# A change to a kernel

A Trainium2 kernel in Tile for eight cores. Each change is traced through the code before it is run; then its result is given, and at the end why.

## The inputs

From the reference program:

~~~python
kernel_name = 'mk_sandwich_d1_jaxref_r8_28a12d'
~~~

The reference program's inputs, by name, type and shape, before any split over the cores:

~~~text
L0_attn_x: bfloat16 [8, 512, 128]
L0_attn_ln_g: bfloat16 [128]
L0_attn_ln_b: bfloat16 [128]
L0_attn_W_in: bfloat16 [128, 512]
L0_attn_conv_w: bfloat16 [256, 1, 4]
L0_attn_conv_b: bfloat16 [256]
L0_attn_W_xp: bfloat16 [256, 40]
L0_attn_W_dt: bfloat16 [8, 256]
L0_attn_dt_bias: bfloat16 [256]
L0_attn_A_log: bfloat16 [256, 16]
L0_attn_D_skip: bfloat16 [256]
L0_attn_W_out: bfloat16 [256, 128]
L0_ffn_W_router: bfloat16 [128, 8]
L0_ffn_b_router: bfloat16 [8]
L0_ffn_W1: bfloat16 [8, 128, 512]
L0_ffn_b1: bfloat16 [8, 512]
L0_ffn_W2: bfloat16 [8, 512, 128]
L0_ffn_b2: bfloat16 [8, 128]
~~~

## The kernel

This version passes the check below. Lines that stand in the diff are not repeated here, as marked.

~~~python
import concourse.bass as bass
from concourse import mybir
dt = mybir.dt
F32, F32R, BF, FH = dt.float32, dt.float32r, dt.bfloat16, dt.float16
ACT = mybir.ActivationFunctionType
OP = mybir.AluOpType
ET = mybir.EngineType
BIG = 1e20
EPS = 1e-5
NCH = 4
T = 128
LNEXP = "natural_log_exp_and_others"
def input_shard_spec():
    return {"L0_attn_x": (("core_a", "core_b", "hbm"), None, None)}
def kernel(tc, ins, outs):
    nc = tc.nc
    out = outs[0]
    x = ins["L0_attn_x"]
    V, S, G, PE = nc.vector, nc.scalar, nc.gpsimd, nc.tensor
    with (
        tc.sbuf_pool(name="w", bufs=1) as wp,
# ... lines 22 to 27 stand in the diff
    ):
# ... lines 29 to 57 stand in the diff
        wrl = wp.tile([128, 8], BF, name="wrl")
        brt = wp.tile([1, 8], BF, name="brt")
        w2 = wp.tile([128, 32, 128], BF, name="w2")
        b2 = wp.tile([1, 1024], BF, name="b2")
        def load_ffn():
            nc.sync.dma_start(out=w1[:], in_=ins["L0_ffn_W1"].rearrange("e i f -> i e f"))
            nc.sync.dma_start(
                out=w1l[:],
                in_=ins["L0_ffn_W1"][:, 127:128, :].rearrange("e i f -> i e f").broadcast_to([128, 8, 512]),
            )
            nc.sync.dma_start(out=wr[:], in_=ins["L0_ffn_W_router"][:, :])
            nc.sync.dma_start(out=wrl[:], in_=ins["L0_ffn_W_router"][127:128, :].broadcast_to([128, 8]))
# ... lines 70 to 81 stand in the diff
        V.memset(xnT[:, 0:3].bitcast(F32), 0.0)
        wxr = wp.tile([128, 2, 128], F32R, name="wxr")
        V.memset(wxr[:].bitcast(F32), 0.0)
        epsc = wp.tile([128, 2], F32, name="epsc")
        V.memset(epsc[:, 0:1], EPS)
        V.memset(epsc[:, 1:2], EPS * EPS)
        onesr = wp.tile([1, 128], F32R, name="onesr")
# ... lines 89 to 103 stand in the diff
            S.activation(l[:], var_ap, ACT.Ln, bias=epsc[:, b:b + 1], scale=scale)
# ... lines 105 to 211 stand in the diff
                PE.transpose(ps[:, h, :], du[:, h, tsl(c)], ident[:])
# ... lines 213 to 256 stand in the diff
                nc.sync.dma_start(out=w1[127:128, :, :], in_=ins["L0_ffn_b1"].rearrange("(o e) f -> o e f", o=1))
        def wr_prep():
            V.tensor_tensor(wrf[:], wr[:], wrl[:], op=OP.subtract)
# ... lines 260 to 266 stand in the diff
            c, j = divmod(s, 8)
            return c, j // 4, j % 4
        def mm_a(s):
            c, h, g = sg(s)
            ps = bank("a", bufs=2)
            for j in range(4):
# ... lines 273 to 279 stand in the diff
            c, h, g = sg(s)
            ps = bank("b", bufs=2)
            PE.matmul(ps[:], lhsT=duT[c][:, h, :], rhs=dBt[c][:, g * 4:g * 4 + 4, :].rearrange("p n t -> p (n t)"), start=True, stop=(c == 0))
# ... lines 283 to 304 stand in the diff
            if h == 0 and g == 0:
                PY[c] = bank("y", [128, 2, T])
            for j in range(4):
                PE.matmul(PY[c][:, h, :], lhsT=id16[:], rhs=Q[s][:, j, :], start=(g == 0 and j == 0), stop=False)
            if g == 3:
                PE.matmul(PY[c][:, h, :], lhsT=dD[:, h, :], rhs=xc[:, h, tsl(c)], start=False, stop=True)
        P = [dict() for _ in range(NCH)]
        def stats(src):
            s6 = cp.tile([128, 6], F32, name="s6")
            V.bn_stats(s6[:], src)
            s2 = cp.tile([128, 2], F32, name="s2")
            V.bn_aggr(s2[:], s6[:])
            r = cp.tile([128, 1], F32, name="r")
            rstd(r[:], s2[:, 1:2], 1)
            return s2, r
        def p_yz(c):
            yz = cp.tile([128, 2, T], F32R, name="yz")
            V.tensor_tensor(yz[:], PY[c][:], sz[:, :, tsl(c)], op=OP.mult)
            P[c]["yz"] = yz
        def p_out(c):
            ps = bank("m", [128, 128])
            for h in range(2):
                PE.matmul(ps[:], lhsT=P[c]["yz"][:, h, :], rhs=wo[:, h, :], start=(h == 0), stop=False)
            PE.matmul(ps[:], lhsT=identb[:], rhs=xn0[:, c, :], start=False, stop=True)
            P[c]["o"] = ps
        def p_ln3(c):
            P[c]["s3"] = stats(P[c]["o"][:])
        def p_x1(c):
# ... lines 333 to 341 stand in the diff
            V.memset(xf[:, 127:128], 1.0)
            V.tensor_scalar(xf[:, 0:127], P[c]["x1"][:, 0:127], s2[:, 0:1], r[:], op0=OP.subtract, op1=OP.mult)
            P[c]["xf"] = xf
        def p_xt(c):
            ps = bank("m", [128, 128])
            PE.transpose(ps[:], P[c]["xf"][:], ident[:])
            xfb = cp.tile([128, 128], BF, name="xfb")
            S.activation(xfb[:], ps[:], ACT.Copy)
            xfT = cp.tile([128, 128], F32, name="xfT")
            V.tensor_copy(xfT[:], ps[:])
            P[c]["xfb"], P[c]["xfT"] = xfb, xfT
        def p_lg(c):
            ps = bank("m", [128, 8])
            PE.matmul(ps[:], lhsT=P[c]["xfT"][:], rhs=wrf[:], start=True, stop=True)
            P[c]["lgp"] = ps
        def p_r1(c):
            lg = cp.tile([128, 8], F32, name="lg")
            V.tensor_copy(lg[:], P[c]["lgp"][:])
            m8 = cp.tile([128, 8], F32, name="m8")
            V.max(m8[:], lg[:])
            nm = cp.tile([128, 1], F32, name="nm")
            V.tensor_scalar(nm[:], m8[:, 0:1], -1.0, None, op0=OP.mult)
            el = cp.tile([128, 8], F32, name="el")
            S.activation(el[:], lg[:], ACT.Exp, bias=nm[:])
            P[c]["r"] = (lg, m8, el)
        def p_r2(c):
            lg, m8, el = P[c]["r"]
            em = cp.tile([128, 8], F32, name="em")
            sm = cp.tile([128, 1], F32, name="sm")
            V.scalar_tensor_tensor(em[:], lg[:], m8[:, 1:2], el[:], op0=OP.is_ge, op1=OP.mult, accum_out=sm[:])
            ri = cp.tile([128, 1], F32, name="ri")
            V.reciprocal(ri[:], sm[:])
            wt = cp.tile([128, 8], F32, name="wt")
            V.tensor_scalar(wt[:], em[:], ri[:], None, op0=OP.mult)
            dW = cp.tile([128, 8, 128], BF, name="dW")
            P[c]["wt"], P[c]["dW"] = wt, dW
        def p_dw(c, g):
            sel(P[c]["dW"][:, g * 4:g * 4 + 4], P[c]["wt"][:, g * 4:g * 4 + 4].unsqueeze(2).broadcast_to([128, 4, 128]), 4)
        def p_l1(c, e, tag="h", eng="S"):
            ps = bank(tag, [128, 4, 128], bufs=2 if tag in "ab" else 1)
            for f in range(4):
                PE.matmul(ps[:, f, :], lhsT=w1[:, e, f * 128:(f + 1) * 128], rhs=P[c]["xfb"][:], start=True, stop=True)
            hr = sp.tile([128, 4, 128], BF, name="hr")
            if eng == "S":
                S.activation(hr[:], ps[:], ACT.Relu)
            else:
                V.tensor_scalar(hr[:], ps[:], 0.0, None, op0=OP.max)
            P[c]["hr", e] = hr
        def p_l2(c, e):
            eh, e4 = divmod(e, 4)
            if e4 == 0:
                ps = bank("e", [128, 4, 128])
                P[c]["E", eh] = ps
                PE.matmul(ps[:].rearrange("p e d -> p (e d)"), lhsT=onesb[:], rhs=b2[:, eh * 512:(eh + 1) * 512], start=True, stop=False)
            ps = P[c]["E", eh]
            for f in range(4):
                PE.matmul(ps[:, e4, :], lhsT=P[c]["hr", e][:, f, :], rhs=w2[:, e * 4 + f, :], start=False, stop=(f == 3 and e4 == 3))
        def p_ye(c, eh):
            if eh == 0:
                P[c]["ye"] = cp.tile([128, 8, 128], BF, name="ye")
            S.activation(P[c]["ye"][:, eh * 4:eh * 4 + 4, :], P[c]["E", eh][:], ACT.Copy)
        def p_cmb(c):
            ps = bank("m", [128, 128])
# ... lines 405 to 464 stand in the diff
                    at(sl + 9 + e, p_l2, c, e)
                    if e % 4 == 3:
                        at(sl + 9 + e, p_ye, c, e // 4)
                at(sl + 7, p_r1, c)
                at(sl + 8, p_r2, c)
# ... lines 470 to 480 stand in the diff
            if s + 2 < NS:
# ... lines 482 to 492 stand in the diff
        mine = outb[:].rearrange("p c d -> p (c d)")
        with tc.collective(replica_groups=[list(range(8))], shared_outs=[every[:]], sems=1) as cc:
            (recv,) = cc.sems
            cc.remote_dma_broadcast_einops(every[:], mine, remote_sem=recv, repeat="R p f -> S p R f")
            cc.wait_inc(recv, 16, acquire=[every[:]])
        nc.sync.dma_start(
            out=out.rearrange("b (c p) d -> p b c d", p=128),
            in_=every[:].rearrange("p b (c d) -> p b c d", d=128),
        )
~~~

## The check

Each version is built for the chip and then run in the instruction-level simulator with its race detector on. The run must end, and the outputs must be finite and agree with the reference within bounds. A version can fail by a data race, a semaphore race, a deadlock, NaN or inf, wrong values, a read of memory that it has not written, or a refusal by the build. The simulator fills memory that was never written with NaN and refuses most reads of bytes that still belong to an earlier tile. Tile gives a tile its slot at its first write; tiles of one tag take their slots in the order in which the code first writes them, while other ready work may be reordered; a deadlock over slots is found when the kernel is built.

## Change 1, to the kernel above

~~~diff
--- before.py
+++ after.py
@@ -22,6 +22,7 @@
         tc.sbuf_pool(name="f", bufs=1) as fp,
         tc.sbuf_pool(name="ch", bufs=2) as cp,
         tc.sbuf_pool(name="sc", bufs=3) as sp,
+        tc.sbuf_pool(name="ac", bufs=5) as ap_,
         tc.psum_pool(name="ps", bufs=1) as pp,
         tc.tile_pool(name="dr", bufs=1, space=bass.MemoryType.DRAM) as dp,
         tc.manual_schedule(engines={ET.PE, ET.Activation, ET.DVE, ET.Pool}),
@@ -29,29 +30,41 @@
         def bank(tag, shape=(128, 512), dtype=F32, bufs=1):
             return pp.tile(list(shape), dtype, name="ps_" + tag, tag=tag, bufs=bufs)
         x_sb = fp.tile([128, NCH, 128], BF, name="x_sb")
-        nc.sync.dma_start(out=x_sb[:], in_=x[0].rearrange("(c p) d -> p c d", p=128))
+        xv = x[0].rearrange("(c p) d -> p c d", p=128)
+        nc.sync.dma_start(out=x_sb[:, 0, :], in_=xv[:, 0, :])
         win = wp.tile([128, 512], BF, name="win")
-        nc.scalar.dma_start(out=win[:], in_=ins["L0_attn_W_in"][:, :])
+        nc.sync.dma_start(out=win[:], in_=ins["L0_attn_W_in"][:, :])
         cwr = wp.tile([128, 1024], BF, name="cwr")
         nc.sync.dma_start(
             out=cwr[:],
             in_=ins["L0_attn_conv_w"].rearrange("d o k -> o (d k)").broadcast_to([128, 1024]),
         )
-        rows = wp.tile([6, 128], BF, name="rows")
-        nc.scalar.dma_start(out=rows[4:6, :], in_=ins["L0_attn_D_skip"].rearrange("(h p) -> h p", p=128))
-        nc.sync.dma_start(out=rows[2:3, :], in_=ins["L0_attn_ln_g"].rearrange("(h p) -> h p", p=128))
-        nc.sync.dma_start(out=rows[3:4, :], in_=ins["L0_attn_ln_b"].rearrange("(h p) -> h p", p=128))
-        nc.sync.dma_start(out=rows[0:2, :], in_=ins["L0_attn_conv_b"].rearrange("(h p) -> h p", p=128))
+        alog = wp.tile([128, 2, 16], BF, name="alog")
+        nc.sync.dma_start(out=alog[:], in_=ins["L0_attn_A_log"].rearrange("(h p) n -> p h n", p=128))
         wxp = wp.tile([128, 2, 40], BF, name="wxp")
         nc.sync.dma_start(out=wxp[:], in_=ins["L0_attn_W_xp"].rearrange("(h p) n -> p h n", p=128))
         wdt = wp.tile([8, 256], BF, name="wdt")
         nc.sync.dma_start(out=wdt[:], in_=ins["L0_attn_W_dt"][:, :])
-        dtrow = wp.tile([1, 256], BF, name="dtrow")
-        nc.sync.dma_start(out=dtrow[:], in_=ins["L0_attn_dt_bias"].rearrange("(o d) -> o d", o=1))
-        alog = wp.tile([128, 2, 16], BF, name="alog")
-        nc.sync.dma_start(out=alog[:], in_=ins["L0_attn_A_log"].rearrange("(h p) n -> p h n", p=128))
-        wout = wp.tile([128, 2, 128], BF, name="wout")
-        nc.scalar.dma_start(out=wout[:], in_=ins["L0_attn_W_out"].rearrange("(h p) n -> p h n", p=128))
+        nc.sync.dma_start(out=x_sb[:, 1:NCH, :], in_=xv[:, 1:NCH, :])
+        onesf = wp.tile([128, 128], F32, name="onesf")
+        G.memset(onesf[:], 1.0)
+        ident = wp.tile([128, 128], F32, name="ident")
+        def sel(out_ap, in_ap, n):
+            G.affine_select(
+                out=out_ap, in_=in_ap,
+                pattern=[[0, n], [-1, 128]] if n > 1 else [[-1, 128]],
+                compare_op=OP.is_equal, fill=0.0, base=0, channel_multiplier=1,
+            )
+        vec = wp.tile([128, 6], F32, name="vec")
+        convb, lng, lnb, dsk = vec[:, 0:2], vec[:, 2:3], vec[:, 3:4], vec[:, 4:6]
+        nc.gpsimd.dma_start(out=lng, in_=ins["L0_attn_ln_g"].rearrange("(p o) -> p o", o=1))
+        nc.gpsimd.dma_start(out=lnb, in_=ins["L0_attn_ln_b"].rearrange("(p o) -> p o", o=1))
+        sel(ident[:], onesf[:], 1)
+        nc.gpsimd.dma_start(out=convb, in_=ins["L0_attn_conv_b"].rearrange("(h p) -> p h", p=128))
+        identb = wp.tile([128, 128], BF, name="identb")
+        G.tensor_copy(identb[:], ident[:])
+        dtr = wp.tile([1, 256], F32R, name="dtr")
+        nc.gpsimd.dma_start(out=dtr[:], in_=ins["L0_attn_dt_bias"].rearrange("(o d) -> o d", o=1))
         w1 = wp.tile([128, 8, 512], BF, name="w1")
         w1l = wp.tile([128, 8, 512], BF, name="w1l")
         wr = wp.tile([128, 8], BF, name="wr")
@@ -70,12 +83,6 @@
             nc.sync.dma_start(out=brt[:], in_=ins["L0_ffn_b_router"].rearrange("(o e) -> o e", o=1))
             nc.sync.dma_start(out=w2[:], in_=ins["L0_ffn_W2"].rearrange("e (f p) d -> p (e f) d", p=128))
             nc.sync.dma_start(out=b2[:], in_=ins["L0_ffn_b2"].rearrange("(o e) d -> o (e d)", o=1))
-        def sel(out_ap, in_ap, n):
-            G.affine_select(
-                out=out_ap, in_=in_ap,
-                pattern=[[0, n], [-1, 128]] if n > 1 else [[-1, 128]],
-                compare_op=OP.is_equal, fill=0.0, base=0, channel_multiplier=1,
-            )
         wz0 = wp.tile([128, 512], BF, name="wz0")
         V.memset(wz0[:], 0.0)
         xnT = fp.tile([128, 3 + 512], F32R, name="xnT")
@@ -89,15 +96,14 @@
         V.memset(onesr[:].bitcast(F32), 1.0)
         onesb = wp.tile([1, 128], BF, name="onesb")
         V.memset(onesb[:], 1.0)
-        onesf = wp.tile([128, 128], F32, name="onesf")
-        G.memset(onesf[:], 1.0)
-        ident = wp.tile([128, 128], F32, name="ident")
-        sel(ident[:], onesf[:], 1)
-        identb = wp.tile([128, 128], BF, name="identb")
-        G.tensor_copy(identb[:], ident[:])
+        dbf = fp.tile([128, 2, 512], BF, name="dbf")
+        for h in range(2):
+            V.memset(dbf[:, h].rearrange("p (c t) -> p c t", t=T)[:, :, 0], BIG)
         pw = bank("h")
-        for i in range(9):
-            PE.matmul(pw[:], lhsT=wz0[:, 0:128], rhs=wz0[:], start=True, stop=True)
+        def warm(n):
+            for i in range(n):
+                PE.matmul(pw[:], lhsT=wz0[:, 0:128], rhs=wz0[:], start=True, stop=True)
+        warm(8)
         S.preload_act_table_set(LNEXP)
         def rstd(out_ap, var_ap, w, scale=1.0, b=0):
             l = cp.tile([128, w], F32, name="lnv", tag=f"lnv{w}")
@@ -105,107 +111,207 @@
             S.activation(out_ap, l[:], ACT.Exp, scale=-0.5)
         st = fp.tile([128, NCH, 6], F32, name="st")
         mv = fp.tile([128, NCH, 2], F32, name="mv")
-        for c in range(NCH):
-            V.bn_stats(st[:, c, :], x_sb[:, c, :])
-        for c in range(NCH):
-            V.bn_aggr(mv[:, c, :], st[:, c, :])
         rr = fp.tile([128, NCH], F32, name="rr")
         r1 = fp.tile([128, NCH], F32, name="r1")
-        rstd(rr[:], mv[:, :, 1], NCH, scale=1.0 + EPS, b=1)
+        xh = fp.tile([128, NCH, 128], F32, name="xh")
         wf = wp.tile([128, 4, 256], F32R, name="wf")
         cwv = cwr[:].rearrange("p (d k) -> p k d", k=4)
-        for k in range(4):
-            G.tensor_tensor(wf[:, k, :], win[:, 0:256], cwv[:, k, :], op=OP.mult)
         wz = wp.tile([128, 256], F32R, name="wz")
-        V.tensor_copy(wz[:], win[:, 256:512])
-        xh = fp.tile([128, NCH, 128], F32, name="xh")
-        psx = bank("a", bufs=2)
-        for c in range(NCH):
-            V.tensor_scalar(xh[:, c, :], x_sb[:, c, :], mv[:, c, 0:1], rr[:, c:c + 1], op0=OP.subtract, op1=OP.mult)
-        psv = bank("m", [128, 6], BF)
-        PE.transpose(psv[:], rows[:], identb[0:6, 0:6])
-        vec = wp.tile([128, 6], F32, name="vec")
-        V.tensor_copy(vec[:], psv[:])
-        convb, lng, lnb, dsk = vec[:, 0:2], vec[:, 2:3], vec[:, 3:4], vec[:, 4:6]
-        for c in range(NCH):
-            PE.transpose(psx[:, c * 128:(c + 1) * 128], xh[:, c, :], ident[:])
-        V.tensor_scalar(xnT[:, 3:515], psx[:], lng, lnb, op0=OP.mult, op1=OP.add)
-        rstd(r1[:], mv[:, :, 1], NCH)
         ea = wp.tile([128, 2, 16], F32, name="ea")
+        sz = fp.tile([128, 2, 512], F32, name="sz")
+        xc = fp.tile([128, 2, 512], F32R, name="xc")
+        def fold(eng, k):
+            eng.tensor_tensor(wf[:, k, :], win[:, 0:256], cwv[:, k, :], op=OP.mult)
+        def norm(eng, c):
+            eng.tensor_scalar(xh[:, c, :], x_sb[:, c, :], mv[:, c, 0:1], rr[:, c:c + 1], op0=OP.subtract, op1=OP.mult)
+        V.bn_stats(st[:, 0, :], x_sb[:, 0, :])
+        V.bn_aggr(mv[:, 0, :], st[:, 0, :])
+        rstd(rr[:, 0:1], mv[:, 0, 1:2], 1, scale=1.0 + EPS, b=1)
         S.activation(ea[:], alog[:], ACT.Exp)
         S.preload_act_table_set("silu_and_others")
-        sz = fp.tile([128, 2, 512], F32, name="sz")
-        xc = fp.tile([128, 2, 512], F32R, name="xc")
-        for h in range(2):
-            ps = bank("b", bufs=2)
-            PE.matmul(ps[:], lhsT=wz[:, h * 128:(h + 1) * 128], rhs=xnT[:, 3:515], start=True, stop=True)
-            S.activation(sz[:, h, :], ps[:], ACT.Silu)
-            ps = bank("a", bufs=2)
-            for k in range(4):
-                PE.matmul(ps[:], lhsT=wf[:, k, h * 128:(h + 1) * 128], rhs=xnT[:, k:k + 512], start=(k == 0), stop=(k == 3))
-            S.activation(xc[:, h, :], ps[:], ACT.Silu, bias=convb[:, h:h + 1])
+        fold(G, 2)
+        norm(V, 0)
+        psx0 = bank("a", [128, 128], bufs=2)
+        PE.transpose(psx0[:], xh[:, 0, :], ident[:])
+        pst = bank("m", [8, 256], BF)
+        for h in range(2):
+            PE.transpose(pst[:, h * 128:(h + 1) * 128], wxp[:, h, 0:8], identb[:])
+        warm(2)
+        fold(V, 0)
+        V.tensor_scalar(xnT[:, 3:131], psx0[:], lng, lnb, op0=OP.mult, op1=OP.add)
+        fold(G, 3)
+        fold(V, 1)
         wxt = wp.tile([8, 256], BF, name="wxt")
-        pst = bank("m", [8, 256], BF)
-        for h in range(2):
-            PE.transpose(pst[:, h * 128:(h + 1) * 128], wxp[:, h, 0:8], identb[:])
-        V.tensor_copy(wxt[:], pst[:])
+        S.activation(wxt[:], pst[:], ACT.Copy)
+        psc = bank("y")
+        for h in range(2):
+            PE.matmul(psc[:, h * 256:(h + 1) * 256], lhsT=wxt[:, h * 128:(h + 1) * 128], rhs=wdt[:], start=True, stop=True)
         wc = wp.tile([128, 2, 256], F32R, name="wc")
-        psc = bank("y")
-        for h in range(2):
-            PE.matmul(psc[:, h * 256:(h + 1) * 256], lhsT=wxt[:, h * 128:(h + 1) * 128], rhs=wdt[:], start=True, stop=True)
-        V.tensor_copy(wc[:].rearrange("p h d -> p (h d)"), psc[:])
-        dtr = wp.tile([1, 256], F32R, name="dtr")
-        V.tensor_copy(dtr[:], dtrow[:])
         V.tensor_copy(wxr[:, :, 0:16], wxp[:, :, 24:40])
         V.tensor_copy(wxr[:, :, 16:32], wxp[:, :, 8:24])
+        S.activation(wc[:].rearrange("p h d -> p (h d)"), psc[:], ACT.Copy)
+        psk0 = bank("b", [128, 2, 128], bufs=2)
+        for h in range(2):
+            for k in range(4):
+                PE.matmul(psk0[:, h, :], lhsT=wf[:, k, h * 128:(h + 1) * 128], rhs=xnT[:, k:k + 128], start=(k == 0), stop=(k == 3))
+            S.activation(xc[:, h, 0:128], psk0[:, h, :], ACT.Silu, bias=convb[:, h:h + 1])
         S.preload_act_table_set(LNEXP)
-        id16 = wp.tile([128, 128], FH, name="id16")
-        G.tensor_scalar(id16[:], ident[:], 16.0, None, op0=OP.mult)
         dA = wp.tile([128, 2, 16, 128], BF, name="dA")
         def dA_piece(h, g):
             sel(dA[:, h, g * 4:g * 4 + 4], ea[:, h, g * 4:g * 4 + 4].unsqueeze(2).broadcast_to([128, 4, 128]), 4)
         dA_piece(0, 0)
         dA_piece(0, 1)
-        dA_piece(0, 2)
-        dD = wp.tile([128, 2, 128], F32R, name="dD")
-        wo = wp.tile([128, 2, 128], F32R, name="wo")
+        for c in range(1, NCH):
+            V.bn_stats(st[:, c, :], x_sb[:, c, :])
+        for c in range(1, NCH):
+            V.bn_aggr(mv[:, c, :], st[:, c, :])
         delta = fp.tile([128, 2, 512], F32, name="delta")
         du = fp.tile([128, 2, 512], F32, name="du")
-        dbf = fp.tile([128, 2, 512], BF, name="dbf")
         a0 = fp.tile([128, NCH, 2, 16], F32, name="a0")
         duT = [None] * NCH
         pst8 = {}
+        ct = fp.tile([16, 512], FH, name="ct")
+        cd = [dp.tile([1, 16, T], FH, name=f"cd{c}") for c in range(NCH)]
+        bT = fp.tile([128, NCH, 16], F32, name="bT")
+        dBt, crep = {}, {}
         def tsl(c):
             return slice(c * T, (c + 1) * T)
-        def pre_a(c, tag):
+        def mm_p(c, tag):
             ps = bank(tag, [128, 2, T])
             for h in range(2):
                 for k in range(2):
                     PE.matmul(ps[:, h, :], lhsT=wc[:, k, h * 128:(h + 1) * 128], rhs=xc[:, k, tsl(c)], start=(k == 0), stop=False)
                 PE.matmul(ps[:, h, :], lhsT=dtr[0:1, h * 128:(h + 1) * 128], rhs=onesr[:], start=False, stop=True)
+            return ps
+        def mm_c(lo, hi, tag):
+            ps = bank(tag, [128, 512])
+            n = hi - lo
+            for k in range(2):
+                PE.matmul(ps[:, 0:n], lhsT=wxr[:, k, :], rhs=xc[:, k, lo:hi], start=(k == 0), stop=(k == 1))
+            return ps
+        def mm_bt(c0, c1, tag):
+            ps = bank(tag, [128, NCH, 16])
+            for c in range(c0, c1):
+                for k in range(2):
+                    PE.matmul(ps[:, c, :], lhsT=xc[:, k, tsl(c)], rhs=wxr[:, k, 16:32], start=(k == 0), stop=(k == 1))
+            return ps
+        def dB_piece(c, g):
+            if g == 0:
+                dBt[c] = cp.tile([128, 16, 128], F32R, name="dB")
+            sel(dBt[c][:, g * 4:g * 4 + 4], bT[:, c, g * 4:g * 4 + 4].unsqueeze(2).broadcast_to([128, 4, 128]), 4)
+        def store_c(c):
+            nc.sync.dma_start(out=cd[c][0], in_=ct[:, tsl(c)])
+        def load_c(c):
+            crep[c] = cp.tile([128, 16, T], FH, name="crep")
+            nc.sync.dma_start(
+                out=crep[c][:].rearrange("p n t -> p (n t)"),
+                in_=cd[c][:].rearrange("c n t -> c (n t)").broadcast_to([128, 16 * T]),
+            )
+        psC = mm_c(0, T, "e")
+        V.tensor_scalar(ct[:, 0:T], psC[0:16, 0:T], 1.0 / 16, None, op0=OP.mult)
+        store_c(0)
+        load_c(0)
+        psB = mm_bt(0, 1, "m")
+        V.tensor_copy(bT[:, 0:1], psB[:, 0:1])
+        ps0 = mm_p(0, "y")
+        m0 = cp.tile([128, 2, T], F32, name="spm")
+        p0 = cp.tile([128, 2, T], F32, name="spr")
+        V.tensor_scalar(p0[:], ps0[:], 0.0, None, op0=OP.max)
+        V.scalar_tensor_tensor(m0[:], p0[:], -2.0, ps0[:], op0=OP.mult, op1=OP.add)
+        e0 = cp.tile([128, 2, T], F32, name="spe")
+        S.activation(e0[:], m0[:], ACT.Exp)
+        l0 = cp.tile([128, 2, T], F32, name="spl")
+        for h in range(2):
+            S.activation(l0[:, h], e0[:, h], ACT.Ln, bias=1.0)
+        dB_piece(0, 0)
+        rstd(rr[:, 1:NCH], mv[:, 1:NCH, 1], NCH - 1, scale=1.0 + EPS, b=1)
+        lo0 = cp.tile([128, 2, T], F32, name="splo")
+        V.tensor_scalar(lo0[:], e0[:], -0.5, 1.0, op0=OP.mult, op1=OP.add)
+        V.tensor_tensor(lo0[:], lo0[:], e0[:], op=OP.mult)
+        duT[0] = fp.tile([128, 2, 128], F32R, name="duT0")
+        psd = [bank("m", [128, 128]), bank("e", [128, 128])]
+        for h in range(2):
+            V.tensor_tensor(l0[:, h], l0[:, h], e0[:, h], op=OP.min)
+            V.tensor_tensor(l0[:, h], l0[:, h], lo0[:, h], op=OP.max)
+            V.tensor_tensor(delta[:, h, 0:T], p0[:, h], l0[:, h], op=OP.add)
+            S.activation(dbf[:, h, 1:T], delta[:, h, 1:T], ACT.Copy)
+            V.tensor_tensor(du[:, h, 0:T], delta[:, h, 0:T], xc[:, h, 0:T].bitcast(F32), op=OP.mult)
+        norm(G, 1)
+        dB_piece(0, 1)
+        dA_piece(0, 2)
+        wrf = wp.tile([128, 8], F32, name="wrf")
+        brf = wp.tile([1, 8], F32, name="brf")
+        xn0 = fp.tile([128, NCH, 128], BF, name="xn0")
+        outb = fp.tile([128, NCH, 128], BF, name="outb")
+        dD = wp.tile([128, 2, 128], F32R, name="dD")
+        wo = wp.tile([128, 2, 128], F32R, name="wo")
+        id16 = wp.tile([128, 128], FH, name="id16")
+        def late_weights():
+            nc.gpsimd.dma_start(out=wz[:], in_=ins["L0_attn_W_in"][:, 256:512])
+            nc.gpsimd.dma_start(out=dsk, in_=ins["L0_attn_D_skip"].rearrange("(h p) -> p h", p=128))
+            nc.gpsimd.dma_start(out=wo[:], in_=ins["L0_attn_W_out"].rearrange("(h p) n -> p h n", p=128))
+        R = {}
+        def rest_ln():
+            norm(G, 2)
+            norm(V, 3)
+            ps = bank("h", [128, 384])
+            for c in range(1, NCH):
+                PE.transpose(ps[:, (c - 1) * 128:c * 128], xh[:, c, :], ident[:])
+            V.tensor_scalar(xnT[:, 131:515], ps[:], lng, lnb, op0=OP.mult, op1=OP.add)
+        def rest_mm():
+            for h, tg in ((0, "y"), (1, "e")):
+                ps = bank(tag=tg)
+                for k in range(4):
+                    PE.matmul(ps[:, 0:384], lhsT=wf[:, k, h * 128:(h + 1) * 128], rhs=xnT[:, 128 + k:512 + k], start=(k == 0), stop=(k == 3))
+                R["c", h] = ps
+            for h, tg in ((0, "m"), (1, "h")):
+                ps = bank(tg)
+                PE.matmul(ps[:], lhsT=wz[:, h * 128:(h + 1) * 128], rhs=xnT[:, 3:515], start=True, stop=True)
+                R["z", h] = ps
+        def rest_silu():
+            S.preload_act_table_set("silu_and_others")
+            for h in range(2):
+                S.activation(xc[:, h, T:512], R["c", h][:, 0:384], ACT.Silu, bias=convb[:, h:h + 1])
+            for h in range(2):
+                S.activation(sz[:, h, :], R["z", h][:], ACT.Silu)
+            S.preload_act_table_set(LNEXP)
+        def rest_bc():
+            ps = mm_c(T, 512, "e")
+            V.tensor_scalar(ct[:, T:512], ps[0:16, 0:384], 1.0 / 16, None, op0=OP.mult)
+            ps = mm_bt(1, NCH, "m")
+            V.tensor_copy(bT[:, 1:NCH], ps[:, 1:NCH])
+            for c in range(1, NCH):
+                store_c(c)
+            load_c(1)
+        def r1_all():
+            rstd(r1[:], mv[:, :, 1], NCH)
+        def pre_a(c):
+            ps = mm_p(c, "h")
             m = cp.tile([128, 2, T], F32, name="spm")
             S.activation(m[:], ps[:], ACT.Abs)
+            p = cp.tile([128, 2, T], F32, name="spr")
+            S.activation(p[:], ps[:], ACT.Relu)
             e = cp.tile([128, 2, T], F32, name="spe")
             S.activation(e[:], m[:], ACT.Exp, scale=-1.0)
+            pst8[c] = [p, e]
+        def pre_b(c):
+            p, e = pst8[c]
             l = cp.tile([128, 2, T], F32, name="spl")
             S.activation(l[:], e[:], ACT.Ln, bias=1.0)
-            pst8[c] = (ps, e, l)
-        def pre_b(c):
-            ps, e, l = pst8[c]
             lo = cp.tile([128, 2, T], F32, name="splo")
-            V.tensor_scalar(lo[:], e[:], -0.5, 1.0, op0=OP.mult, op1=OP.add)
-            V.tensor_tensor(lo[:], lo[:], e[:], op=OP.mult)
+            S.activation(lo[:], e[:], ACT.Square, scale=0.5 ** 0.5)
+            G.tensor_tensor(lo[:], e[:], lo[:], op=OP.subtract)
+            pst8[c] += [l, lo]
+        def pre_c(c):
+            p, e, l, lo = pst8[c]
             V.tensor_tensor(l[:], l[:], e[:], op=OP.min)
             V.tensor_tensor(l[:], l[:], lo[:], op=OP.max)
-            V.scalar_tensor_tensor(delta[:, :, tsl(c)], ps[:], 0.0, l[:], op0=OP.max, op1=OP.add)
-        def pre_c(c):
-            S.activation(dbf[:, :, tsl(c)], delta[:, :, tsl(c)], ACT.Copy)
-            V.tensor_tensor(du[:, :, tsl(c)], delta[:, :, tsl(c)], xc[:, :, tsl(c)].bitcast(F32), op=OP.mult)
-            if c > 0:
-                V.tensor_tensor(
-                    a0[:, c], ea[:], delta[:, :, c * T:c * T + 1].broadcast_to([128, 2, 16]), op=OP.mult)
-                S.activation(a0[:, c], a0[:, c], ACT.Exp, scale=-1.0)
-            V.memset(dbf[:, :, c * T:c * T + 1], BIG)
+            V.tensor_tensor(delta[:, :, tsl(c)], p[:], l[:], op=OP.add)
+            S.activation(dbf[:, :, c * T + 1:(c + 1) * T], delta[:, :, c * T + 1:(c + 1) * T], ACT.Copy)
+            G.tensor_tensor(du[:, :, tsl(c)], delta[:, :, tsl(c)], xc[:, :, tsl(c)].bitcast(F32), op=OP.mult)
+            V.tensor_tensor(
+                a0[:, c], ea[:], delta[:, :, c * T:c * T + 1].broadcast_to([128, 2, 16]), op=OP.mult)
+            S.activation(a0[:, c], a0[:, c], ACT.Exp, scale=-1.0)
         def pre_d(c, tag):
             ps = bank(tag, [128, 2, 128])
             for h in range(2):
@@ -213,44 +319,6 @@
             t = fp.tile([128, 2, 128], F32R, name=f"duT{c}")
             S.activation(t[:], ps[:], ACT.Copy)
             duT[c] = t
-        pre_a(0, "h")
-        psC = bank("b", bufs=2)
-        for k in range(2):
-            PE.matmul(psC[:], lhsT=wxr[:, k, :], rhs=xc[:, k, :], start=(k == 0), stop=(k == 1))
-        ct = fp.tile([16, 512], FH, name="ct")
-        S.activation(ct[:], psC[0:16, :], ACT.Copy, scale=1.0 / 16)
-        cd = dp.tile([NCH, 16, T], FH, name="cd")
-        nc.sync.dma_start(out=cd[:].rearrange("c n t -> n c t"), in_=ct[:].rearrange("n (c t) -> n c t", c=NCH))
-        psBT = bank("e", [128, NCH, 16])
-        for c in range(NCH):
-            for k in range(2):
-                PE.matmul(psBT[:, c, :], lhsT=xc[:, k, tsl(c)], rhs=wxr[:, k, 16:32], start=(k == 0), stop=(k == 1))
-        bT = fp.tile([128, NCH, 16], F32, name="bT")
-        V.tensor_copy(bT[:], psBT[:])
-        dBt = {}
-        def dB_piece(c, g):
-            if g == 0:
-                dBt[c] = cp.tile([128, 16, 128], F32R, name="dB")
-            sel(dBt[c][:, g * 4:g * 4 + 4], bT[:, c, g * 4:g * 4 + 4].unsqueeze(2).broadcast_to([128, 4, 128]), 4)
-        dB_piece(0, 0)
-        dB_piece(0, 1)
-        crep = {}
-        def load_c(c):
-            crep[c] = cp.tile([128, 16, T], FH, name="crep")
-            nc.sync.dma_start(
-                out=crep[c][:].rearrange("p n t -> p (n t)"),
-                in_=cd[c:c + 1].rearrange("c n t -> c (n t)").broadcast_to([128, 16 * T]),
-            )
-        load_c(0)
-        load_ffn()
-        load_c(1)
-        pre_b(0)
-        pre_c(0)
-        pre_d(0, "m")
-        wrf = wp.tile([128, 8], F32, name="wrf")
-        brf = wp.tile([1, 8], F32, name="brf")
-        xn0 = fp.tile([128, NCH, 128], BF, name="xn0")
-        outb = fp.tile([128, NCH, 128], BF, name="outb")
         def w1_piece(e):
             V.tensor_tensor(w1[:, e, :], w1[:, e, :], w1l[:, e, :], op=OP.subtract)
             if e == 7:
@@ -260,7 +328,7 @@
             V.tensor_copy(brf[:], brt[:])
             nc.sync.dma_start(out=wrf[127:128, :], in_=brf[:])
         def xn0_piece(c):
-            G.tensor_scalar(xn0[:, c, :], x_sb[:, c, :], mv[:, c, 0:1], r1[:, c:c + 1], op0=OP.subtract, op1=OP.mult)
+            V.tensor_scalar(xn0[:, c, :], x_sb[:, c, :], mv[:, c, 0:1], r1[:, c:c + 1], op0=OP.subtract, op1=OP.mult)
         NS = NCH * 8
         A, B_, H, Q, CAR, PY = {}, {}, {}, {}, {}, {}
         def sg(s):
@@ -273,7 +341,7 @@
                 PE.matmul(ps[:, j * T:(j + 1) * T], lhsT=dA[:, h, g * 4 + j, :], rhs=dbf[:, h, tsl(c)], start=True, stop=True)
             A[s] = ps
         def exp_a(s):
-            a = sp.tile([128, 512], F32, name="a")
+            a = ap_.tile([128, 512], F32, name="a")
             S.activation(a[:], A[s][:], ACT.Exp, scale=-1.0)
             A[s] = a
         def mm_b(s):
@@ -283,22 +351,32 @@
             if c > 0:
                 PE.matmul(ps[:].rearrange("p (n t) -> p n t", t=T)[:, :, 0], lhsT=identb[:], rhs=CAR[c - 1][:, h, g * 4:g * 4 + 4], start=False, stop=True)
             B_[s] = ps
+        NP = [2, 3, 3, 2]
+        H32, H16 = {}, {}
+        def hview(s):
+            c, h, g = sg(s)
+            return H32[(c, h)][:, g, :] if g < NP[c] else H16[(c, h)][:, g - NP[c], :]
         def scan(s):
             c, h, g = sg(s)
             if g == 0:
-                H[(c, h)] = sp.tile([128, 4, 512], F32, name="hs")
-            V.tensor_tensor_scan(H[(c, h)][:, g, :], A[s][:], B_[s][:], 0.0, op0=OP.mult, op1=OP.add)
-            if g == 3 and c + 1 < NCH:
-                if h == 0:
-                    CAR[c] = cp.tile([128, 2, 16], BF, name="carry")
+                H32[(c, h)] = sp.tile([128, 3, 512], F32, name="hs")
+            if g == NP[c]:
+                H16[(c, h)] = sp.tile([128, 2, 512], FH, name="hh")
+            V.tensor_tensor_scan(hview(s), A[s][:], B_[s][:], 0.0, op0=OP.mult, op1=OP.add)
+        def carry(c, h):
+            if h == 0:
+                CAR[c] = cp.tile([128, 2, 16], BF, name="carry")
+            k = NP[c]
+            for t, lo, hi in ((H32[(c, h)], 0, k), (H16[(c, h)], k, 4)):
                 V.tensor_tensor(
-                    CAR[c][:, h, :],
-                    H[(c, h)][:].rearrange("p g (n t) -> p (g n) t", t=T)[:, :, T - 1],
-                    a0[:, c + 1, h, :], op=OP.mult)
+                    CAR[c][:, h, lo * 4:hi * 4],
+                    t[:, 0:hi - lo].rearrange("p g (n t) -> p (g n) t", t=T)[:, :, T - 1],
+                    a0[:, c + 1, h, lo * 4:hi * 4], op=OP.mult)
         def qmul(s):
             c, h, g = sg(s)
-            q = sp.tile([128, 4, T], FH, name="q")
-            G.tensor_tensor(q[:].rearrange("p n t -> p (n t)"), H[(c, h)][:, g, :], crep[c][:, g * 4:g * 4 + 4, :].rearrange("p n t -> p (n t)"), op=OP.mult)
+            eng = G if g < NP[c] else V
+            q = sp.tile([128, 4, T], FH, name="q", bufs=6)
+            eng.tensor_tensor(q[:].rearrange("p n t -> p (n t)"), hview(s), crep[c][:, g * 4:g * 4 + 4, :].rearrange("p n t -> p (n t)"), op=OP.mult)
             Q[s] = q
         def ysum(s):
             c, h, g = sg(s)
@@ -333,9 +411,10 @@
             s2, r = P[c]["s3"]
             x1 = sp.tile([128, 128], F32, name="x1")
             V.tensor_scalar(x1[:], P[c]["o"][:], s2[:, 0:1], r[:], op0=OP.subtract, op1=OP.mult)
-            V.tensor_tensor(x1[:], x1[:], x_sb[:, c, :], op=OP.add)
+            (V if c == NCH - 1 else G).tensor_tensor(x1[:], x1[:], x_sb[:, c, :], op=OP.add)
             P[c]["x1"] = x1
-            P[c]["s4"] = stats(x1[:])
+        def p_ln4(c):
+            P[c]["s4"] = stats(P[c]["x1"][:])
         def p_xf(c):
             s2, r = P[c]["s4"]
             xf = cp.tile([128, 128], F32, name="xf")
@@ -405,60 +484,108 @@
             for e in range(8):
                 PE.matmul(ps[:], lhsT=P[c]["dW"][:, e, :], rhs=P[c]["ye"][:, e, :], start=(e == 0), stop=(e == 7))
             P[c]["M"] = ps
-            P[c]["s5"] = stats(ps[:])
+        def p_ln5(c):
+            P[c]["s5"] = stats(P[c]["M"][:])
         def p_fin(c):
             s2, r = P[c]["s5"]
             of = cp.tile([128, 128], F32, name="of")
             V.tensor_scalar(of[:], P[c]["M"][:], s2[:, 0:1], r[:], op0=OP.subtract, op1=OP.mult)
-            V.tensor_tensor(outb[:, c, :], of[:], P[c]["x1"][:], op=OP.add)
-        prog = {}
+            (V if c == NCH - 1 else G).tensor_tensor(outb[:, c, :], of[:], P[c]["x1"][:], op=OP.add)
+        prog, early = {}, {}
         def at(s, fn, *a):
             prog.setdefault(s, []).append((fn, a))
         for i, (h, g) in enumerate([(0, 3), (1, 0), (1, 1), (1, 2), (1, 3)]):
             at(i, dA_piece, h, g)
         at(0, dB_piece, 0, 2)
         at(1, dB_piece, 0, 3)
-        for c, s0, tg in ((1, 0, "h"), (2, 2, "e"), (3, 4, "h")):
-            at(s0, pre_a, c, tg)
-            at(s0 + 1, pre_b, c)
-            at(s0 + 2, pre_c, c)
-            at(s0 + 3, pre_d, c, "m")
-        for c in range(1, NCH):
+        at(0, rest_ln)
+        at(1, late_weights)
+        at(1, rest_mm)
+        at(2, rest_silu)
+        at(2, lambda: G.tensor_scalar(id16[:], ident[:], 16.0, None, op0=OP.mult))
+        at(3, rest_bc)
+        at(3, load_ffn)
+        at(4, r1_all)
+        for h in range(2):
+            at(3, lambda h=h: sel(dD[:, h, :], dsk[:, h:h + 1].broadcast_to([128, 128]), 1))
+        at(4, pre_a, 1)
+        at(4, pre_b, 1)
+        at(5, pre_c, 1)
+        at(6, pre_d, 1, "m")
+        for g in range(4):
+            at(4 + g, dB_piece, 1, g)
+        for c in range(NCH):
+            at(4 + c, xn0_piece, c)
+        for e in range(8):
+            at(6 + e // 2, w1_piece, e)
+        at(11, wr_prep)
+        for c in range(2, NCH):
+            b = 8 * (c - 1)
+            at(b + 1, pre_a, c)
+            at(b + 2, pre_b, c)
+            at(b + 3, pre_c, c)
+            at(b + 4, pre_d, c, "m")
             for g in range(4):
-                at(8 * (c - 1) + 4 + g, dB_piece, c, g)
-            if c >= 2:
-                at(8 * (c - 1) + 2, load_c, c)
-        for h in range(2):
-            at(3 + h, lambda h=h: sel(dD[:, h, :], dsk[:, h:h + 1].broadcast_to([128, 128]), 1))
-        at(5, lambda: S.activation(wo[:], wout[:], ACT.Copy))
-        for c in range(NCH):
-            at(6 + c, xn0_piece, c)
-        for e in range(8):
-            at(4 + e, w1_piece, e)
-        at(12, wr_prep)
+                at(b + 4 + g, dB_piece, c, g)
+            at(b + 2, load_c, c)
+        for c in range(NCH - 1):
+            at(8 * c + 6, carry, c, 0)
+            at(8 * c + 7, carry, c, 1)
+        ylist, qv = {}, {}
+        for s in range(NCH * 8):
+            c, h, g = sg(s)
+            if c == 0:
+                y = max(5, s + 3)
+            elif s == 8:
+                y = 11
+            else:
+                y = s + 2
+            ylist.setdefault(y, []).append(s)
+            if g >= NP[c]:
+                qv.setdefault(s if s == NS - 1 else max(4, s + 1), []).append(s)
         for c in range(NCH):
             sl = 8 * c + 7
-            at(sl + 2, p_yz, c)
-            at(sl + 3, p_out, c)
-            at(sl + 3, p_ln3, c)
-            at(sl + 4, p_x1, c)
-            at(sl + 5, p_xf, c)
-            at(sl + 6, p_xt, c)
-            at(sl + 7, p_lg, c)
+            d = 1 if c == 0 else 0
             last = c == NCH - 1
-            if not last:
+            at(sl + 2 + d, p_yz, c)
+            at(sl + 3 + d, p_out, c)
+            at(sl + 3 + d, p_ln3, c)
+            at(sl + 4 + d, p_x1, c)
+            at(sl + 5, p_ln4, c)
+            at(sl + 5 + d, p_xf, c)
+            at(sl + 6 + d, p_xt, c)
+            if c < 2:
+                at(sl + 7 + d, p_lg, c)
                 for e in range(8):
                     at(sl + 7 + e, p_l1, c, e)
                     at(sl + 8 + e, p_l2, c, e)
                     if e % 4 == 3:
                         at(sl + 8 + e, p_ye, c, e // 4)
+                at(sl + 7 + d, p_r1, c)
+                at(sl + 8 + d, p_r2, c)
+                at(sl + 9 + d, p_dw, c, 0)
+                at(sl + 10 + d, p_dw, c, 1)
+                at(sl + 16, p_cmb, c)
+                at(sl + 16, p_ln5, c)
+                at(sl + 17, p_fin, c)
+            elif c == 2:
+                at(sl + 6, p_lg, c)
                 at(sl + 7, p_r1, c)
+                tags = ["h", "h", "h", "a", "h", "a", "h", "a"]
+                off = [7, 7, 8, 8, 8, 8, 9, 9]
+                for e in range(8):
+                    at(sl + off[e], p_l1, c, e, tags[e])
+                    at(sl + off[e] + 1, p_l2, c, e)
+                    if e % 4 == 3:
+                        at(sl + off[e] + 1, p_ye, c, e // 4)
                 at(sl + 8, p_r2, c)
-                at(sl + 9, p_dw, c, 0)
-                at(sl + 10, p_dw, c, 1)
-                at(sl + 16, p_cmb, c)
-                at(sl + 17, p_fin, c)
+                at(sl + 8, p_dw, c, 0)
+                at(sl + 8, p_dw, c, 1)
+                at(sl + 10, p_cmb, c)
+                at(sl + 11, p_ln5, c)
+                at(sl + 11, p_fin, c)
             else:
+                at(sl + 7, p_lg, c)
                 tags = ["h", "a", "b", "a", "b", "h", "a", "b"]
                 for e in range(8):
                     at(sl + 7 + e, p_l1, c, e, tags[e], "S" if e % 2 == 0 else "V")
@@ -470,11 +597,16 @@
                 at(sl + 9, p_dw, c, 0)
                 at(sl + 9, p_dw, c, 1)
                 at(sl + 17, p_cmb, c)
+                at(sl + 17, p_ln5, c)
                 at(sl + 17, p_fin, c)
         mm_a(0)
-        exp_a(0)
-        mm_b(0)
-        mm_a(1)
+        for h in range(2):
+            PE.transpose(psd[h][:], du[:, h, 0:T], ident[:])
+            S.activation(duT[0][:, h, :], psd[h][:], ACT.Copy)
+            if h == 0:
+                exp_a(0)
+                mm_b(0)
+                mm_a(1)
         for s in range(0, max(max(prog), NS + 2) + 1):
             if s + 1 < NS:
                 mm_b(s + 1)
@@ -482,11 +614,14 @@
                 mm_a(s + 2)
             if s + 1 < NS:
                 exp_a(s + 1)
-            if 0 <= s - 2 < NS:
-                ysum(s - 2)
             if s < NS:
                 scan(s)
-                qmul(s)
+                if sg(s)[2] < NP[sg(s)[0]]:
+                    qmul(s)
+            for t in qv.get(s, []):
+                qmul(t)
+            for t in ylist.get(s, []):
+                ysum(t)
             for fn, a in prog.get(s, []):
                 fn(*a)
         every = fp.tile([128, 8, NCH * 128], BF, name="every")
~~~

### Trace

1. Hunks in order.
   - Pools: a pool `ac` with bufs=5.
   - Loads: `x_sb` is split; `rows`, `dtrow`, `wout` go; `vec`, `dtr` and later `wz`, `wo` are filled by `nc.gpsimd` DMAs; `sel`, `ident`, `identb` move up.
   - `dbf` gets its BIG columns once; warm-up is 8+2 matmuls in tag "h".
   - Prologue: chunk 0 alone goes through conv, B/C and softplus, and `norm(G, 1)` stands there too; `rest_*` does the rest for chunks 1 to 3 inside the loop; `cd` becomes four DRAM tiles; `pre_a`..`pre_c` change.
   - `xn0_piece` moves to V; `a` to the new pool; `hs` shrinks to 3 rows and `hh` (fp16) is added; `carry` is split out; `q` gets bufs=6 and two engines.
   - `p_ln4`, `p_ln5` are split off; G takes some adds.
   - The schedule lists `prog`, `qv`, `ylist` are rewritten; c=2 gets its own FFN packing.

2. Banks. The tags are h, m, y, e with one and a, b with two: 8 banks, as PSUM has. No new tag appears.

3. New DMAs. `lng`, `lnb`, `convb`, `dsk` cast BF input into F32 columns of `vec`; `dtr`, `wz`, `wo` cast into F32R. The Trainium skill ties a casting DMA to the GpSimd path, and all seven use `nc.gpsimd`. `convb` as "(h p) -> p h" has a last-dim step of 128 elements; the skill calls this one descriptor per element, slow but not illegal. Whether the builder objects is not shown, so some doubt stays. HWDGE loads write BF tiles only, without a cast.

4. Removed names. `rows`, `psv`, `dtrow` and `wout` lost their readers in the same diff (`psv` transpose, `dtr` copy, `wo` activation). `wz` is written by `late_weights` at s=1, listed before `rest_mm` at s=1. `dsk` is loaded at s=1 and read by the `dD` selects at s=3. `wo` is first read by `p_out(0)` at s=11.

5. Conv windows. Chunk 0 reads `xnT[:, k:k + 128]`, columns 0..130; 0..2 are zeroed and 3..130 written. The rest reads 128+k..511+k, top 514; `rest_ln` wrote 131..514. The 384 outputs go to `xc[:, h, T:512]`. Every column is written before it is read.

6. `dbf`. Columns 0, 128, 256, 384 of each half are BIG from the start; the copies write only 1..T-1 of each chunk. `mm_a` of chunk 0 follows both chunk-0 copies. Chunk 1: `pre_c(1)` at s=5, `mm_a(8)` at s=6. Chunk 2: s=11 against s=14. Chunk 3: s=19 against s=22. All covered.

7. Softplus. `m0 = -2*relu(x) + x = -|x|`; `lo0 = (1 - 0.5e)*e`. Later chunks: Square with scale sqrt(0.5) gives e²/2 and G forms e - e²/2. The values agree. G's operands here are SBUF; S moved |x| and relu out of PSUM first. Each V op has one PSUM tensor input.

8. `dA`, `dB`, `duT`. `mm_a(3)` at s=1 reads `dA(0,3)` from s=0; `mm_a(4)` at s=2 reads (1,0) from s=1. `mm_b(2)` at s=1 reads `dB_piece(0,2)` from s=0. Chunk 1: pieces at 4..7, `duT[1]` at 6, `mm_b(8)` at s=7. Chunk 3: pieces at 20..23, `mm_b(24)` at 23, when piece 0 is old. The third `dB` tile, at s=12, replaces `dBt[0]`, last read by `mm_b(7)` at s=6.

9. `carry`. `mm_b(8)` at the top of s=7 reads `CAR[0][:, 0, 0:4]`. `carry(0,0)` ran at s=6 and needs scans 0..3 and `a0[:, 1]` from `pre_c(1)` at s=5. `carry(0,1)` runs at s=7 after scan(7), and `mm_b(12)` comes at s=11. With NP=2 it covers 0:8 and 8:16; with NP=3, 0:12 and 12:16, reading only row 0 of `hh`, which g=3 wrote. No unwritten row is read.

10. `q`, six slots. First-write order: 0, 1, 4, 2, 3, 5, 6, 8, 7, 9. The first six precede `ysum` 0, 1, 2 at s=5. The seventh, q6 at s=7, replaces q0. q8 replaces q1, q7 replaces q2 (`ysum(2)` at s=5), q9 replaces q3. In steady state `ysum` follows by two steps. At the end `qv[31]` is [30, 31], and ysum 30 and 31 come at 32 and 33. No slot circle.

11. PY in "y". `ysum(7)` at s=10, then `p_yz(0)` in prog[10]; `ysum(8)` opens PY[1] at s=11. Chunk 1: `ysum(15)` and `p_yz(1)` at 17, PY[2] at 18. Chunk 0 of "y" opens at s=5, after `rest_silu` read the conv bank at s=2.

12. "m" at s=12. Does `pre_d(2)` block on `p_out(0)`? prog[12] lists `pre_d(2)` before `p_x1(0)`, and `p_x1(0)` still reads the `p_out(0)` bank. PE must therefore wait for V. V before `p_x1(0)` has scan(12) and qmul(11); scan(12) needs `mm_b(12)` and `exp_a(12)`, issued at s=11. `rstd` of s3 is on S at s=11, ahead of S's copy for `pre_d(2)`. Nothing V needs lies behind the blocked transposes: a stall, not a cycle.

13. `hr`, three slots, chunk 2. At s=31 the list is p_l2(0), p_l2(1), p_l1(2), (3), (4), (5). hr3 takes hr0's slot and hr4 takes hr1's, both released by earlier PE work. hr5 needs hr2's slot, released by p_l2(2) at s=32, later in the text. Does PE reach it without S passing hr5? Between them PE has only `ysum(30)`, which needs V's qmul(30), placed before prog[31]. PSUM for p_l1(4) waits for hr2's Relu, before hr5 on S; p_l1(5) uses an "a" bank. So p_l2(2) runs, hr5 proceeds, then `p_ye(0)`, then p_l2(4) reopens "e". hr6 and hr7 wait for p_l2(3) and p_l2(4), both earlier on PE. No cycle.

14. Remaining "m" and "e". `p_cmb(0)` 23 to `p_fin(0)` 24, `p_out(2)` 26 to 27, `p_lg(2)` 29 to 30, `p_cmb(1)` 31 to 32, `p_cmb(2)` 33 to `p_fin(2)` 34, listed ahead of `p_out(3)`. `p_ye(2,1)` at 33 is appended before `p_cmb(2)`. `psC` is read before `psd[1]` is written; rest_mm's "e" and "m" are read at s=2 or drained before s=3's new tiles.

15. d offsets. For c=0 `p_ln4` sits at sl+5=12, as does `p_x1` (sl+4+1); `p_x1` is appended first. `p_xf` 13, `p_xt` 14 before p_l1(0) at 14. `stats` tiles (two slots) never have three live. x1 of chunk 3, at 35, replaces chunk 0's, done at 24.

16. `crep` and `cd`. load_c(2) at s=10 replaces crep[0], last read by qmul(7) at s=8; load_c(3) at 18 replaces crep[1], last read at 16. Each `cd[c]` is stored at or before s=3 and loaded after.

17. Space: about 53 + 39 + 47 + 29 KiB plus 6 for `q` and 10 for `a`, near 184 of 208 KiB.

18. Numerics: `hh` holds scan outputs in fp16 while the scan still reads fp32 `a` and PSUM; `C` is scaled by 1/16 and `id16` restores it. Overflow would need states above 65504, which nothing suggests. A scan with fp16 output is not named as refused by the Trainium skill.

19. Weighing. No certain fault was met. The riskiest new access is hr5 at s=31, closed by p_l2(2) being reachable on PE with only `ysum(30)` before it. Residual risks are a build objection to the strided loads or the fp16 scan, and a slot circle missed. The forecast is a pass.

Verdict before the run: it passes the check (chance of passing: 76 in 100).

### Result

The version passed the check.

## Why change 1 passed

A near version read memory that it had not written, or went out of bounds:

~~~text
concourse.bass_interp.WorkerFailure: Worker process crashed during simulation: 1 (exit code 1), 2 (exit code 1), 3 (exit code 1), 4 (exit code 1), 5 (exit code 1), 6 (exit code 1), 7 (exit code 1), 8 (exit code 1)
Worker 1 raised RuntimeError: Attempt to read data for sbuf tensor a0_236 (id: 47) accessed memory that's uninitialized
(The other workers' errors are in this exception's `raised`, and on stderr.)
~~~

From that version to this one:

~~~diff
--- before.py
+++ after.py
@@ -364,13 +364,13 @@
                 H16[(c, h)] = sp.tile([128, 2, 512], FH, name="hh")
             V.tensor_tensor_scan(hview(s), A[s][:], B_[s][:], 0.0, op0=OP.mult, op1=OP.add)
-            if g == 3 and c + 1 < NCH:
-                if h == 0:
-                    CAR[c] = cp.tile([128, 2, 16], BF, name="carry")
-                k = NP[c]
-                for t, lo, hi in ((H32[(c, h)], 0, k), (H16[(c, h)], k, 4)):
-                    V.tensor_tensor(
-                        CAR[c][:, h, lo * 4:hi * 4],
-                        t[:, 0:hi - lo].rearrange("p g (n t) -> p (g n) t", t=T)[:, :, T - 1],
-                        a0[:, c + 1, h, lo * 4:hi * 4], op=OP.mult)
+        def carry(c, h):
+            if h == 0:
+                CAR[c] = cp.tile([128, 2, 16], BF, name="carry")
+            k = NP[c]
+            for t, lo, hi in ((H32[(c, h)], 0, k), (H16[(c, h)], k, 4)):
+                V.tensor_tensor(
+                    CAR[c][:, h, lo * 4:hi * 4],
+                    t[:, 0:hi - lo].rearrange("p g (n t) -> p (g n) t", t=T)[:, :, T - 1],
+                    a0[:, c + 1, h, lo * 4:hi * 4], op=OP.mult)
         def qmul(s):
             c, h, g = sg(s)
@@ -529,4 +529,7 @@
                 at(b + 4 + g, dB_piece, c, g)
             at(b + 2, load_c, c)
+        for c in range(NCH - 1):
+            at(8 * c + 6, carry, c, 0)
+            at(8 * c + 7, carry, c, 1)
         ylist, qv = {}, {}
         for s in range(NCH * 8):
~~~

The place most easily broken is the chunk-boundary product that reads `a0[:, c + 1, h, lo * 4:hi * 4]`. The change delays chunk 1's softplus, so `pre_c(1)`, the writer of `a0[:, 1]`, now runs at s=5. The near version formed the product inside `scan` under `if g == 3`. For c=0, h=0 that is scan(3) at s=3, before any line had written `a0[:, 1]`.

Its message, "tensor a0_236 ... accessed memory that's uninitialized", names the buffer but not the instruction. The only other reader of `a0` is the in-place Exp in `pre_c`, which follows its own V write, so the reader is that V multiply. Chunks 1 and 2 had the same inversion: scan(11) and scan(19) precede `pre_c(2)` and `pre_c(3)`, which sit in `prog[11]` and `prog[19]`.

Here `at(8 * c + 6, carry, c, 0)` puts the read at s=6, 14 and 22, after `pre_c` at 5, 11 and 19. It is still ahead of the use: `mm_b(8)`, `mm_b(16)` and `mm_b(24)` are issued at the top of s=7, 15 and 23.

The kernel before the change also multiplied in `scan`; there `at(s0 + 2, pre_c, c)` with s0=0 placed `pre_c(1)` at s=2, ahead of scan(3).

The deciding rule, from the check and the message: a write must precede a read in program order, because a later write cannot supply it.

On a chip. No chip run of this version is shown, and a pass in the simulator leaves that open.

The trace in hindsight. The forecast was right. Step 9 decided it: `carry(0,0)` at s=6 needs `a0[:, 1]` from `pre_c(1)` at s=5, and `mm_b(8)` follows at s=7. It worked out the product's timing only at the first boundary; 14 after 11 and 22 after 19 also hold.

Two sentences are too wide as written, without harm to the forecast. Step 3 says that HWDGE loads write BF tiles only, but `load_c` fills the FH tile `crep` and `wr_prep` a row of the F32 tile `wrf` through `nc.sync`, both without a cast. Step 7 says that each V op has one PSUM input; it is at most one, as the min and max on `l0` have none. Recounted and agreeing: the `q` order 0, 1, 4, 2, 3, 5, 6, 8, 7, 9; hr5 at s=31 against `p_l2(2)` at s=32; the 184 KiB total.

Step 19 ranked hr5 as riskiest, while the near run shows `a0` was a nearer edge. The pass settles the build doubts of steps 3 and 18 about the casting, strided loads and the fp16 scan output. No step rested on left-out lines.

To carry over. When a change delays the producer of a buffer in a step schedule, find every reader of it, including one buried in another step's function such as the product in `scan`, and recompute at each chunk boundary that the write comes before the read and the read before its consumer.
